# A change to a kernel

A Trainium2 kernel in Tile. Each change is traced through the code before it is run; then its result is given, and at the end why.

## The inputs

From the reference program:

~~~python
kernel_name = 'mk_adj_preln_d4_adj_64_d51e58'
~~~

The reference program's inputs, by name, type and shape:

~~~text
x: float32 [16, 1024, 64]
adj: float32 [16, 1024, 1024]
nodemask: bool [16, 1024]
L0_gnn_kernel: float32 [64, 64]
L1_gnn_W: float32 [64, 256]
L1_gnn_b: float32 [64]
L2_gnn_W1: float32 [64, 128]
L2_gnn_b1: float32 [128]
L2_gnn_W2: float32 [128, 64]
L2_gnn_b2: float32 [64]
L3_gnn_weight: float32 [64, 64]
L3_gnn_bias: float32 [64]
~~~

## The kernel

This version passes the check below. Parts that the changes do not touch are left out, as marked.

~~~python
import heapq
from contextlib import ExitStack
import numpy as np
import concourse.bass as bass
import concourse.tile as tile
from concourse import mybir
from concourse.bass import ds
from concourse.masks import make_identity
F32 = mybir.dt.float32
F16 = mybir.dt.float16
BF16 = mybir.dt.bfloat16
F8 = mybir.dt.float8e4
# ... lines 13 to 19 left out
P = 128
N = 1024
T = N // P
HT = T // 2
F = 64
H = 128
K = 16
TG = 2
E = 8
# ... lines 29 to 35 stand in the diff
    "_1": dict(u=2, h2=2, prod_sb=2, ft_sb=2),
    "_b": dict(agg=1, ft_sb=1, hid=1, u=1, prod_sb=1),
}
ROW_BUFS = 5
PASSES = 3
PERIOD = 556.0
LATER = dict(
    graph=-2633.0, rank=-1721.0, lists=-2501.0, table=1920.0, layer1=351.0, sort=377.0, out=1952.0, const=-512.0
# ... lines 44 to 51 left out
def packed():
    parts = [(r, s, k) for s in range(T) for k, r in enumerate(rows_of(s)) if r < P]
    out = []
    for r, s, k in sorted(parts, reverse=True):
        for g in out:
            at = sum(x[3] for x in g)
            if at + r <= P:
                g.append((s, k, at, r))
                break
        else:
            out.append([(s, k, 0, r)])
    return out
def regular(some, n, k):
    out = []
    while some:
        best = None
        for size in range(1, len(some) + 1):
            if some[0] + size - 1 not in some:
                break
            for period in range(size, n):
                if size > 1 and (
                    n % period or any((some[0] + d) % period + size > period for d in (0, k))
# ... lines 74 to 76 left out
                while all(some[0] + many * period + i in some for i in range(size)):
                    many += 1
                if best is None or size * many > best[1] * best[3]:
                    best = some[0], size, period, many
            if best is None or size > best[1] * best[3]:
                best = some[0], size, size, 1
        first, size, period, many = best
        taken = [first + m * period + i for m in range(many) for i in range(size)]
        some = [i for i in some if i not in taken]
        out.append(best)
    return out
def blocks(v, at, d):
    first, size, period, many = at
    first += d
    if many == 1:
        return v[:, :, first : first + size, :]
    if size == 1:
        return v[:, :, first : first + (many - 1) * period + 1 : period, :]
    v = v.rearrange("p g (m q) f -> p g m q f", q=period)
    return v[:, :, first // period : first // period + many, first % period :, :][
        :, :, :, 0:size, :
# ... lines 98 to 104 left out
def over_features(v):
    return v.unsqueeze(2).to_broadcast([v.shape[0], v.shape[1], F])
def tops(x):
    axes = "abcd"[: len(x.shape) - 1]
    names = " ".join(axes)
    v = x.bitcast(BF16).rearrange(f"{names} (f two) -> {names} f two", two=2)
    return v[(slice(None),) * len(x.shape) + (1,)]
def by_row(index):
    return index.apply(lambda ap: bass.IndirectOffsetOnAxis(ap=ap, axis=0))
def over_tiles(v):
    return v.unsqueeze(1).to_broadcast([v.shape[0], T, v.shape[1]])
def _sizes(side, known):
    axes, inside = [], None
    for word in side.replace("(", " ( ").replace(")", " ) ").split():
        if word == "(":
            inside = []
        elif word == ")":
            axes.append(inside)
            inside = None
        elif inside is None:
            axes.append([word])
        else:
            inside.append(word)
    return axes
def rearranged(shape, pattern, known):
    left, right = (_sizes(x, known) for x in pattern.split("->"))
    known = dict(known)
    for n, names in zip(shape, left):
# ... lines 133 to 136 left out
class Noted:
    def __init__(self, base, shape, make, dtype=None):
        self.base, self.shape, self.make = base, tuple(shape), make
        self.dtype = dtype or base.dtype
    def view(self, shape, f, dtype=None):
        return Noted(self.base, shape, lambda: f(self.make()), dtype or self.dtype)
    def bitcast(self, dtype):
        size = mybir.dt.size
        n = self.shape[-1] * size(self.dtype) // size(dtype)
        return self.view((*self.shape[:-1], n), lambda t: t.bitcast(dtype), dtype)
    def __getitem__(self, key):
        shape = np.broadcast_to(np.int8(0), self.shape)[key].shape
        return self.view(shape, lambda t: t[key])
    def rearrange(self, pattern, **known):
        shape = rearranged(self.shape, pattern, known)
        return self.view(shape, lambda t: t.rearrange(pattern, **known))
    def unsqueeze(self, axis):
        shape = self.shape[:axis] + (1,) + self.shape[axis:]
        return self.view(shape, lambda t: t.unsqueeze(axis))
    def to_broadcast(self, shape):
        return self.view(shape, lambda t: t.to_broadcast(shape))
    def apply(self, f):
        return self.view(self.shape, f)
class Base:
    def __init__(self, dtype, psum=False, room=None, loose=False):
        self.dtype, self.psum, self.room, self.loose = dtype, psum, room, loose
        self.tile, self.writers, self.readers, self.users = None, [], [], []
class PlanPool:
    def __init__(self, plan, pool, bufs, psum):
        self.plan, self.pool, self.bufs, self.psum = plan, pool, bufs, psum
        self.rooms = {}
    def tile(self, shape, dtype, name, tag=None, bufs=None):
        tag = tag or name
        bufs = bufs or self.bufs
        room = self.rooms.setdefault(tag, [])
        base = Base(dtype, self.psum, (room, len(room), bufs))
        room.append(base)
        def make():
            if base.tile is None:
                base.tile = self.pool.tile(list(shape), dtype, name=name, tag=tag, bufs=bufs)
            return base.tile
        return Noted(base, shape, make)
# ... lines 179 to 190 stand in the diff
        base = Base(dtype, loose=loose)
        return Noted(base, tile.shape, lambda: tile)
    def note(self, engine, op, args, kw):
        s = Step()
        s.at, s.engine, s.f, s.args, s.kw = len(self.steps), engine, op, args, kw
        outs = [kw["out"] if "out" in kw else args[0]]
        if kw.get("accum_out") is not None:
            outs.append(kw["accum_out"])
# ... lines 199 to 208 stand in the diff
        for x in outs:
            if not isinstance(x, Noted) or x.base.loose:
                continue
            b = x.base
            for r in b.readers:
# ... lines 214 to 216 left out
            if b.room and not b.users:
                room, n, bufs = b.room
                if n >= bufs:
                    for u in room[n - bufs].users:
                        wait(u, True)
                if n:
                    wait(room[n - 1].users[0], False)
        for x in ins:
            x.base.readers.append(s)
            x.base.users.append(s)
        for x in outs:
            if isinstance(x, Noted) and not x.base.loose:
                b = x.base
                if b.readers:
                    b.writers, b.readers = [], []
                b.writers.append(s)
                b.users.append(s)
        after.pop(s, None)
        s.after = list(after.items())
        self.steps.append(s)
    def listed(self, links, want):
        left, ready = [0] * len(self.steps), [0.0] * len(self.steps)
        start, done = [0.0] * len(self.steps), []
        for after in links:
            for n, _ in after:
                left[n] += 1
        engine = [self.ENGINES.index(s.engine) for s in self.steps]
        wait, now = ([[] for _ in self.ENGINES] for _ in range(2))
        free = [0.0] * len(self.ENGINES)
        for i, n in enumerate(left):
            if not n:
                heapq.heappush(wait[engine[i]], (0.0, want[i], i))
        while len(done) < len(self.steps):
            best = None
            for e, at in enumerate(free):
                while wait[e] and wait[e][0][0] <= at:
# ... lines 253 to 255 left out
                if t is not None and (best is None or t < best[0]):
# ... lines 257 to 261 left out
            done.append(i)
            for n, lag in links[i]:
                ready[n] = max(ready[n], end + lag)
                left[n] -= 1
                if not left[n]:
                    heapq.heappush(wait[engine[n]], (ready[n], want[n], n))
        return start, done
    def order(self):
        steps = self.steps
        on, back = ([[] for _ in steps] for _ in range(2))
        alone = [0.0] * len(steps)
        for s in steps:
            for a, ends in s.after:
                if ends:
# ... lines 276 to 278 left out
                on[a.at].append((s.at, lag))
                back[s.at].append((a.at, lag))
                if a.batch == s.batch:
                    t = alone[a.at] + (a.cost + a.land if ends else 0.0)
                    alone[s.at] = max(alone[s.at], t)
        want = [alone[s.at] + s.batch * PERIOD + LATER[s.stage] for s in steps]
        best = None
        for n in range(PASSES):
            start, done = self.listed(on, want)
            length = max(t + s.cost + s.land for t, s in zip(start, steps))
            if best is None or length < best[0]:
# ... lines 290 to 303 left out
class PlanEngine:
    def __init__(self, plan, name):
        self.plan, self.name = plan, name
    def __getattr__(self, op):
        return lambda *args, **kw: self.plan.note(self.name, op, args, kw)
def cost(engine, op, out, ins, kw):
    size = {id(x): int(np.prod(x.shape[1:])) for x in (out, *ins)}
    n = max(size.values())
    wide = [x for x in (out, *ins) if isinstance(x, Noted) and size[id(x)] > 1]
# ... lines 313 to 319 stand in the diff
        n = size[id(out)]
        if op == "transpose":
            return (0.068 if narrow else 0.13), 0.25
        if any(getattr(x, "dtype", None) in (BF16, F16, F8) for x in (*wide, *kw.values())):
            return max(0.06, n * 0.235e-3), 0.25
        return max(0.215, n * 1.84e-3), 0.25
    if engine == "scalar":
        pointers = sum(
            not isinstance(kw.get(x, 0), (int, float)) for x in ("scale", "bias")
        )
        more = 0.1 if kw.get("accum_out") is not None else 0.0
# ... lines 331 to 334 left out
    if op == "bn_stats":
        return 0.067 + 1.03e-3 * size[id(ins[0])], 0.1
# ... lines 337 to 340 left out
    if op in ("tensor_scalar", "tensor_copy") and not psum:
        more = 0.05 if any(size[id(x)] == 1 for x in ins) else 0.0
# ... lines 343 to 346 left out
class Phased:
    def __init__(self, kernel, pool):
        self.kernel, self.pool = kernel, pool
    def tile(self, shape, dtype, name, tag=None, **kw):
        return self.pool.tile(shape, dtype, name=name, tag=(tag or name) + self.kernel.phase, **kw)
class Kernel:
    phase = ""
    def __init__(self, tc, ins, out):
        self.tc, self.nc, self.ins, self.out = tc, tc.nc, ins, out
        self.B = ins["x"].shape[0]
    def constants(self, pool, work, psum):
        nc, ins = self.nc, self.ins
        ident = pool.tile([P, P], F32, name="ident")
        make_identity(nc, ident)
        ident_bf = pool.tile([P, P], BF16, name="ident_bf")
        nc.vector.tensor_copy(ident_bf, ident)
        off_diag = pool.tile([P, P], BF16, name="off_diag")
        nc.vector.tensor_scalar(off_diag, ident, -1.0, 1.0, ALU.mult, ALU.add)
        self.ident, self.ident_bf, self.off_diag = ident, ident_bf, off_diag
        io = work.tile([P, N], I32, name="io")
        nc.gpsimd.iota(io, pattern=[[-1, N]], base=N, channel_multiplier=0)
        self.keys = pool.tile([P, N], F16, name="keys")
        nc.vector.tensor_copy(self.keys, io)
        ik = work.tile([P, K], I32, name="ik")
# ... lines 371 to 374 left out
        nc.vector.memset(self.eps, 1e-5)
        self.ones = pool.tile([P, 1], F32, name="ones")
        nc.vector.memset(self.ones, 1.0)
        wbd = pool.tile([P, 6, P], F32, name="wbd")
        nc.vector.memset(wbd, 0.0)
# ... lines 380 to 386 stand in the diff
            )
        for k in range(4):
            ps = psum.tile([P, F], F32, name="ps", tag="tr")
            nc.tensor.transpose(ps, wd[:, k].rearrange("o h f -> o (h f)"), ident[0:F, 0:F])
            nc.vector.tensor_copy(wbd[0:F, 1 + k, 0:F], ps[0:F])
# ... lines 392 to 402 left out
        self.bias = {}
        for name in ("L1_gnn_b", "L2_gnn_b2", "L3_gnn_bias"):
            t = pool.tile([P, F], F32, name=f"bias_{name}")
            nc.sync.dma_start(
                out=t, in_=ins[name].rearrange("(o f) -> o f", o=1).to_broadcast([P, F])
# ... lines 408 to 414 stand in the diff
            for n in range(3):
                part = work.tile([1, F], BF16, name=f"bias_part{n}")
                nc.vector.tensor_copy(part, rest)
                nc.sync.dma_start(out=t[n : n + 1, :], in_=part)
                if n < 2:
                    left = work.tile([1, F], F32, name=f"bias_left{n}")
                    nc.vector.tensor_tensor(left, rest, part, ALU.subtract)
                    rest = left
            self.bias_parts[name] = t
        rows = self.B * T
        m8 = work.tile([rows, P], ins["nodemask"].dtype, name="m8")
        nc.sync.dma_start(out=m8, in_=ins["nodemask"].rearrange("b (t p) -> (b t) p", p=P))
        mf = work.tile([rows, P], F32, name="mf")
        nc.vector.tensor_copy(mf, m8)
        ps = psum.tile([P, rows], F32, name="ps_m", tag="tr")
        nc.tensor.transpose(ps, mf, ident[0:rows, 0:rows])
# ... lines 431 to 435 left out
    def counted(self, pool, work, name, shape, pattern, base=0, step=0, dtype=F32):
        n = int(np.prod(shape))
        io = work.tile([P, n], I32, name=f"{name}_i")
        view = io if len(pattern) == 1 else io.rearrange(
            "p (a b) -> p a b", b=pattern[-1][1]
        )
        self.nc.gpsimd.iota(view, pattern=pattern, base=base, channel_multiplier=step)
        out = pool.tile([P, *shape], dtype, name=name)
        flat = out if len(shape) == 1 else out.rearrange("p a b -> p (a b)")
        self.nc.vector.tensor_copy(flat, io)
        return out
    def sorted_constants(self, pool, work, psum):
# ... lines 448 to 459 left out
        io = work.tile([P, N], I32, name="numbers_i", tag="io")
        nc.gpsimd.iota(io, pattern=[[1, N]], base=0, channel_multiplier=0)
        nc.vector.tensor_copy(self.numbers[:, 0:N], io)
        nc.vector.memset(self.numbers[:, N : N + E], 4.0 * N)
        d = self.counted(work, work, "col_row", [P], [[1, P]], step=-1)
        self.upper = pool.tile([P, P], BF16, name="upper")
        nc.vector.tensor_scalar(self.upper, d, 0.0, None, ALU.is_gt)
        self.classes = self.counted(pool, work, "classes", [C], [[1, C]])
        self.starts = self.counted(pool, work, "starts", [T + 1], [[P, T + 1]])
        kv = self.counted(work, work, "kv", [T * C], [[-1, T], [T, C]])
        w = T * C
        ps = psum.tile([w, P], F32, name="kvt", tag="tr")
        nc.tensor.transpose(ps, kv, self.ident)
        kvt = work.tile([w, 1], F32, name="kvt_sb")
        nc.vector.tensor_copy(kvt, ps[:, 0:1])
        self.before = pool.tile([w, w], BF16, name="before")
        nc.vector.tensor_scalar(self.before, kv[0:w, :], kvt, None, ALU.is_lt)
        d = self.counted(work, work, "col_past", [3 * P], [[1, 3 * P]], base=-P, step=-1)
# ... lines 478 to 481 left out
        node = self.counted(work, work, "node_of", [HT, 2], [[P, HT], [HT * P, 2]], step=1)
        self.given = pool.tile([P, self.B * T, 2], F16, name="given")
        for b in range(self.B):
            nc.vector.tensor_copy(
                self.given[:, b * T : (b + 1) * T, 0], node.rearrange("p a b -> p (a b)")
            )
        nc.vector.tensor_copy(self.given[:, :, 1], self.mask)
        place = self.counted(work, work, "place_of", [T], [[P, T]], step=1)
# ... lines 490 to 497 left out
        for k, r in enumerate(ROWS):
# ... lines 499 to 516 left out
    def pool(self, ctx, name, bufs, space=None):
# ... lines 518 to 526 left out
        def pool(what, bufs, space=None):
# ... lines 528 to 530 left out
        self.p_x = pool("x", 1)
        self.p_sort = pool("sort", 2 if deep else 1)
# ... lines 533 to 538 left out
    def feat(self, name, tag, bufs):
        if self.phase:
            tag, bufs = name, FAST_BUFS[self.phase][name]
        return self.p_x.tile([P, T, F], F32, name=name, tag=tag, bufs=bufs)
# ... lines 543 to 546 left out
    def factor(self, name="factor"):
        return self.feat(name, "factor", 4)
# ... lines 549 to 562 left out
        nc.scalar.activation(sd, var, AF.Sqrt, bias=self.eps, scale=1.0 / F)
# ... lines 564 to 572 left out
        ps = self.ps_prod.tile([P, HT * P], F32, name="prod")
# ... lines 574 to 591 left out
    def times(self, ps, ft, n, start=True, stop=True, one_group=False):
# ... lines 593 to 601 left out
        ps = self.ps_node.tile([P, T, F], F32, name="node")
# ... lines 603 to 608 left out
        ps = self.ps_node.tile([P, HT * P], F32, name="featm", tag="node")
# ... lines 610 to 615 left out
    def sorted_slots(self, cur, n, inner, other, p=1):
        nc = self.nc
        while p < n:
            k = p
            while k >= 1:
# ... lines 621 to 623 left out
                lo = 0 if k == p else k * inner
# ... lines 625 to 630 left out
                x0, x1 = mid[0][:, :, :, 0, :], mid[0][:, :, :, 1, :]
# ... lines 632 to 652 left out
        at = self.p_at.tile([P, T, N], F32, name="at")
# ... lines 654 to 712 left out
    def neighbours(self, nbs, rems, over, key_all=None):
        nc = self.nc
        first = self.p_small.tile([P, T, K], F32, name="first")
        for t in range(T):
# ... lines 717 to 727 left out
            rest = self.p_m.tile([P, N], F16, name="rest")
# ... lines 729 to 740 left out
        count = self.p_small.tile([P, T], F32, name="count")
        nc.vector.tensor_reduce(count, valid[:, :, 0 : K - 1], AX.X, ALU.add)
        weights = self.p_small.tile([P, T, K], F32, name="weights")
# ... lines 744 to 748 left out
    def quantiles(self, h, idx, weights, table):
        nc = self.nc
        agg = self.activations("agg")
        for g in range(T // TG):
# ... lines 753 to 755 left out
            av = a.rearrange("p (t k f) -> p t k f", t=TG, f=F)
# ... lines 757 to 784 left out
    def marked(self, pool, name, flags, n):
# ... lines 786 to 791 left out
        for at in range(0, width, 8):
# ... lines 793 to 798 left out
        where = pool.tile([1, order.shape[1]], I32, name=f"{name}_where")
# ... lines 800 to 808 left out
        ps = psum.tile([1, n], F32, name=f"{name}_any", tag="tr")
        nc.tensor.matmul(ps, lhsT=self.ones, rhs=over, start=True, stop=True)
# ... lines 811 to 813 left out
    def sort_all(self, h, key_all, over, agg):
        nc, tc = self.nc, self.tc
        with tc.tile_pool(name="all", bufs=1) as pool:
# ... lines 817 to 823 left out
            io = pool.tile([P, N], I32, name="ranks_i")
# ... lines 825 to 828 left out
            where, many = self.marked(pool, "slots", flags, T)
            many = nc.values_load(many[0:1, 0:1], min_val=0, max_val=T)
            with tc.For_i(0, many) as i:
# ... lines 832 to 837 left out
                count = pool.tile([P, 1], F32, name="count_n")
                nc.vector.tensor_reduce(count, near, AX.X, ALU.add)
                nc.vector.tensor_scalar(count, count, -1.0, None, ALU.add)
                weights = pool.tile([P, N], F32, name="weights_n")
# ... lines 842 to 865 left out
    def redo(self):
        nc, tc = self.nc, self.tc
        with ExitStack() as ctx:
# ... lines 869 to 871 left out
            batch = pool.tile([1, self.B], F32, name="batch_flags")
# ... lines 873 to 875 left out
            where, many = self.marked(pool, "batches", batch, self.B)
# ... lines 877 to 888 left out
        def pool(what, bufs, space=None):
            made = self.pool(ctx, f"fast_{what}", bufs, space)
            return Phased(self, PlanPool(self.plan, made, bufs, space is PSUM))
        self.plan = Plan(self.nc)
# ... lines 893 to 895 left out
        self.p_x = pool("x", 1)
        self.p_u = pool("u", 1)
        self.p_f = pool("f", 3)
        self.p_sort = pool("sort", 1)
        self.ps_tr = pool("ps_tr", 2, PSUM)
        self.ps = pool("ps", 1, PSUM)
# ... lines 902 to 905 left out
    def bank(self, kind, shape=(P, T, F)):
        return self.ps.tile(shape, F32, name=kind, tag="node" if self.phase == "_0" else kind)
    def fast_graph(self, b):
        nc = self.nc
        at = self.p_at.tile([P, T, N], F8, name="at")
# ... lines 911 to 931 left out
    def by_degree(self, b, n1, found):
# ... lines 933 to 949 left out
        ps = self.ps_tr.tile([P, HT * P], F32, name="ranks", tag="tr")
        flat = ps[:, 0:w]
        ps = flat.rearrange("p (s c) -> p s c", s=T)
# ... lines 953 to 956 left out
        rank = p.tile([P, T], F32, name="rank")
# ... lines 958 to 988 left out
        ps = self.ps_tr.tile([P, HT * P], F32, name="sorted", tag="tr")
        ps = ps[:, 0 : T * PAY].rearrange("p (s c) -> p s c", s=T)
# ... lines 991 to 1004 left out
    def dilated(self, b, near, meta):
        nc = self.nc
        p = self.p_small
        node = meta[:, 1, :]
# ... lines 1009 to 1035 left out
        for lo, hi, first in ((0, 2, 0), (2, T + 1, 1)):
# ... lines 1037 to 1078 left out
        nc.vector.tensor_scalar(base, node[:, 0:1], FAR + float(b * N * N), None, ALU.add)
        where = p.tile([P, 2], U32, name="where")
        nc.vector.scalar_tensor_tensor(
            where, which, float(N), base.to_broadcast([P, 2]), ALU.mult, ALU.add
        )
        both = p.tile([2 * DILATED, 1], U32, name="both")
        for n in range(2):
            nc.sync.dma_start(
                out=both[n * DILATED : (n + 1) * DILATED, :], in_=where[0:DILATED, n : n + 1]
# ... lines 1088 to 1090 left out
        nc.gpsimd.indirect_dma_start(
# ... lines 1092 to 1094 left out
            in_offset=by_row(both),
# ... lines 1096 to 1105 left out
        near_h = self.p_lists.tile([P, T + 1, E], F16, name="near_h", bufs=3)
        nc.vector.tensor_scalar(near_h, near, float(N), None, ALU.min)
        self_idx = self.p_lists.tile([P, T], U32, name="self_idx")
        nc.vector.tensor_scalar(self_idx, node, float(N), None, ALU.min)
# ... lines 1110 to 1129 left out
        nc.scalar.activation(dist, dist, AF.Relu, bias=self.quarter, scale=-0.25)
        part = dist.rearrange("p (n s) k -> p n (s k)", n=3)
        weights = self.p_lists.tile([P, T, K], F32, name="weights")
        flat = weights.rearrange("p s k -> p (s k)")
        nc.vector.scalar_tensor_tensor(flat, part[:, 1], 2.0, part[:, 0], ALU.mult, ALU.add)
        nc.vector.tensor_tensor(flat, flat, part[:, 2], ALU.add)
        return idx, near_h, self_idx, weights
    def own(self, idx, s):
        return idx[:, 0:2, :].rearrange("p g e -> p (g e)") if s == 0 else idx[:, s + 1, :]
    def gather(self, out, table, index):
        self.nc.gpsimd.indirect_dma_start(
# ... lines 1141 to 1143 left out
            in_offset=by_row(index),
        )
    def fast_quantiles(self, table, lists):
        nc = self.nc
        idx, near, self_idx, weights = lists
# ... lines 1149 to 1162 stand in the diff
            empty += [k for q, k in places if q == s and k > len(rows)]
            while empty:
                av, group, k = places[s, empty[0]]
                many = 1
                while many < len(empty) and places[s, empty[many]][1:] == (group, k + many):
                    many += 1
                nc.scalar.copy(
                    av[:, group, k : k + many, :],
# ... lines 1171 to 1173 left out
        ps = self.bank("moved")
        for g, group in enumerate(shared):
            for n, (s, k, at, r) in enumerate(group):
                nc.tensor.matmul(
# ... lines 1178 to 1181 left out
                    stop=n == len(group) - 1,
                )
        shared_idx = self.p_lists.tile([P, len(shared)], U32, name="shared_idx")
        nc.scalar.copy(shared_idx, ps[:, 0, 0 : len(shared)])
        pieces = [(g, *x) for g, group in enumerate(shared) for x in group]
        staged = {}
        for first in range(0, len(pieces), T):
            ps = self.bank("moved")
            some = pieces[first : first + T]
            for n, (g, s, k, at, r) in enumerate(some):
                rows = sum(x[3] for x in shared[g])
                if g not in staged:
                    staged[g] = self.p_lists.tile([P, F], F32, name=f"staged{g}", bufs=1)
# ... lines 1195 to 1197 left out
                    lhsT=self.shift[0:rows, P + at : P + at + r],
                    rhs=staged[g][0:rows, :],
                    start=True,
                    stop=True,
                )
# ... lines 1203 to 1210 stand in the diff
                for k, r in enumerate(rows):
# ... lines 1212 to 1245 stand in the diff
        where = list(where)
        while p < n:
            k = p
            while k >= 1:
                lo = 0 if k == p else k
                low = [
                    i
                    for c in range(0, n, 2 * p)
                    for i in range(c + lo, min(c + 2 * p - lo, n - k))
                    if (i - c - lo) % (2 * k) < k
                ]
                alike = {}
                for i in low:
                    alike.setdefault((where[i], where[i + k]), []).append(i)
                for (x0, x1), some in alike.items():
                    for at in regular(some, n, k):
                        x = blocks(views[x0], at, 0), blocks(views[x1], at, k)
                        y = blocks(views[1 - x0], at, 0), blocks(views[1 - x1], at, k)
                        for out, op in zip(y, (ALU.min, ALU.max)):
                            nc.vector.tensor_tensor(out, *x, op)
                for i in low:
                    where[i], where[i + k] = 1 - where[i], 1 - where[i + k]
                k //= 2
            p *= 2
        return where
    def parts(self, x):
        nc = self.nc
        rest = self.p_u.tile([P, T, F], F32, name="rest")
        lo = self.p_u.tile([P, T, F], BF16, name="lo")
        yield tops(x)
        nc.vector.tensor_tensor(rest, x, tops(x), ALU.subtract)
        yield tops(rest)
        nc.vector.tensor_tensor(lo, rest, tops(rest), ALU.subtract)
        yield lo
    def fast_product(self, at, u, plus_self, more=None):
        nc = self.nc
        ps = self.bank("prod", (P, HT * P))
        for n, part in enumerate(self.parts(u)):
# ... lines 1284 to 1296 left out
        out = self.factor("prod_sb").rearrange("p s f -> p (s f)")
        nc.scalar.copy(out, ps)
        return out
    def add_turned(self, ps, x):
        for q in range(HT):
            self.nc.tensor.matmul(
                ps[:, q * P : (q + 1) * P],
                lhsT=x[:, 2 * q : 2 * q + 2, :].rearrange("p h f -> p (h f)"),
                rhs=self.ident,
# ... lines 1306 to 1308 left out
    def unsorted(self, agg, h, meta):
        nc = self.nc
        parts = list(self.parts(agg))
        ps = self.bank("prod", (P, HT * P))
        for s in range(T):
# ... lines 1314 to 1317 left out
            for n, part in enumerate(parts):
# ... lines 1319 to 1328 left out
        out = self.factor("ft_sb").rearrange("p s f -> p (s f)")
# ... lines 1330 to 1332 left out
        at, rs, nbs, rems = self.graph(b, mask)
        return (at, rs, *self.neighbours(nbs, rems, over, key_all))
    def to_table(self, b, at, rs, product, table):
# ... lines 1336 to 1347 left out
        d1 = self.p_small.tile([P, T], F32, name="d1")
# ... lines 1349 to 1356 left out
        ps = self.ps_node.tile([P, T, F], F32, name="node")
# ... lines 1358 to 1360 left out
        x1 = self.residual("x1")
# ... lines 1362 to 1370 left out
        ps = self.ps_node.tile([P, T, F], F32, name="node")
# ... lines 1372 to 1374 left out
        nc.vector.tensor_tensor(x2, x2, over_tiles(self.bias["L1_gnn_b"]), ALU.add)
        acc = self.ps_acc.tile([P, T, F], F32, name="acc")
        for k in range(1, 4):
            pt = product(at, u, True)
            self.times(acc, pt, 1 + k, start=k == 1, stop=k == 3, one_group=True)
            if k < 3:
                ps = self.node_major(pt)
                u = self.factor("u")
                nc.vector.tensor_tensor(u, ps, over_features(d11), ALU.mult)
        y = self.scratch("y")
        nc.vector.tensor_tensor(y, acc, over_features(d1), ALU.mult)
# ... lines 1386 to 1395 left out
    def to_output(self, b, at, mask, product, x2, ot):
        nc = self.nc
        ps = self.ps_node.tile([P, T, F], F32, name="node")
        for half in range(2):
            pm = self.ps_prod.tile([H, HT * P], F32, name="prod")
            nc.tensor.matmul(pm, lhsT=self.w1[:, half, :], rhs=ot, start=True, stop=True)
            hid = self.factor("hid").rearrange("p s f -> p (s f)")
            nc.scalar.activation(hid, pm, AF.Relu, bias=self.b1)
# ... lines 1404 to 1412 left out
        nc.vector.tensor_tensor(y, ps, over_tiles(self.bias["L2_gnn_b2"]), ALU.add)
# ... lines 1414 to 1417 left out
        u = self.factor("u")
        self.relu_scaled(u, xc, rstd)
        pt = product(at, u, False)
        ps = self.ps_node.tile([P, T, F], F32, name="node")
# ... lines 1422 to 1424 left out
        nc.vector.tensor_tensor(x4, x4, over_tiles(self.bias["L3_gnn_bias"]), ALU.add)
        for half in range(2):
            nc.scalar.dma_start(out=nodes(self.out[ds(b, 1)], half), in_=x4[:, half::2, :])
    def layers(self, b, mask, graph, redo):
        at, rs, idx, weights = graph
        table = self.p_dram.tile([N, F], F32, name="table")
        x2, h = self.to_table(b, at, rs, self.product, table)
        agg = self.quantiles(h, idx, weights, table)
        self.sort_all(h, *redo, agg)
        self.nc.vector.tensor_tensor(agg, agg, h, ALU.add)
        self.to_output(b, at, mask, self.product, x2, self.feature_major(agg))
    def fast_normed(self, n, x, *factors):
# ... lines 1437 to 1447 left out
        nc.scalar.activation(sd, var, AF.Sqrt, bias=self.eps, scale=1.0 / F)
# ... lines 1449 to 1453 left out
        for m, f in enumerate(factors):
            if f is None:
                out.append((rstd, base))
                continue
            sc = p.tile([P, T], F32, name=f"sc{n}_{m}")
            nc.vector.tensor_tensor(sc, rstd, f, ALU.mult)
            bs = p.tile([P, T], F32, name=f"bs{n}_{m}")
            nc.vector.tensor_tensor(bs, base, f, ALU.mult)
# ... lines 1462 to 1472 stand in the diff
            lhsT=self.ones_bf[0:3, :],
            rhs=self.bias_parts[name].unsqueeze(1).to_broadcast([3, T, F]),
# ... lines 1475 to 1483 stand in the diff
        nc.vector.tensor_scalar(rs, rs, 1.0, None, ALU.add)
        nc.vector.tensor_scalar(root, rs, 1e-30, None, ALU.max)
        nc.scalar.activation(root, root, AF.Sqrt)
        d0 = self.p_small.tile([P, T], F32, name="d0")
        nc.vector.reciprocal(d0, root)
        nc.vector.tensor_scalar(rs, rs, 0.0, None, ALU.is_gt)
        nc.vector.tensor_tensor(d0, d0, rs, ALU.mult)
        d1 = self.p_small.tile([P, T], F32, name="d1")
        nc.vector.tensor_scalar(root, root, 1e-7, None, ALU.add)
        nc.vector.reciprocal(d1, root)
        d11 = self.p_small.tile([P, T], F32, name="d11")
        nc.vector.tensor_tensor(d11, d1, d1, ALU.mult)
        norm, = self.fast_normed(0, x, d0)
        u = self.factor("u")
        self.by_node(u, x, AF.Relu, *norm)
        pt = self.fast_product(at, u, True)
        ps = self.bank("node")
        self.times(ps, pt, 0)
        self.by_node(ps, ps, AF.Relu, d0)
        nc.vector.tensor_tensor(x, x, ps, ALU.add)
        self.phase, self.plan.stage = "_1", "layer1"
        norm, = self.fast_normed(0, x, root)
        u = self.factor("u")
        self.by_node(u, x, AF.Relu, *norm)
        ps = self.bank("node", (P, HT * P))
        for q in range(HT):
            pair = u[:, 2 * q : 2 * q + 2, :].rearrange("p h f -> p (h f)")
            nc.tensor.transpose(ps[:, q * P : (q + 1) * P], pair, self.ident)
        gt = self.factor("ft_sb").rearrange("p s f -> p (s f)")
        nc.scalar.copy(gt, ps)
        ps = self.bank("node")
        self.times(ps, gt, 4)
        for k in range(3, 0, -1):
            u = self.factor("u")
            self.by_node(u, ps, AF.Copy, d11)
            pt = self.fast_product(at, u, True, (self.wbd[:, k, :], gt))
            ps = self.bank("node")
            for q in range(HT):
# ... lines 1522 to 1530 stand in the diff
        for half in range(2):
            nc.scalar.dma_start(
                out=nodes(table[0:N, :].rearrange("(o n) f -> o n f", o=1), half),
                in_=h[:, half::2, :],
            )
        return x, h
    def fast_to_output(self, b, at, x, ot):
        nc = self.nc
        ps = self.bank("node")
        self.biased(ps, "L2_gnn_b2")
        for half in range(2):
            pm = self.bank("prod", (H, HT * P))
            nc.tensor.matmul(pm, lhsT=self.w1[:, half, :], rhs=ot, start=True, stop=True)
            hid = self.factor("hid").rearrange("p s f -> p (s f)")
            nc.scalar.activation(hid, pm, AF.Relu, bias=self.b1)
# ... lines 1546 to 1553 left out
        mask = self.mask[:, b * T : (b + 1) * T]
        self.by_node(ps, ps, AF.Copy, mask)
        nc.vector.tensor_tensor(x, x, ps, ALU.add)
        norm, = self.fast_normed(1, x, None)
        u = self.factor("u")
        self.by_node(u, x, AF.Relu, *norm)
# ... lines 1560 to 1567 stand in the diff
        if isinstance(x, Noted):
            return x.make()
        if isinstance(x, dict):
            return {k: self.made(v) for k, v in x.items()}
        return x
    def fast(self, const, more, work):
        nc, plan = self.nc, self.plan
        self.overs = [
            plan.fixed(self.over[:, b * T : (b + 1) * T], F32) for b in range(self.B)
        ]
        self.tables = [
            plan.fixed(self.p_tables.tile([N + 1, F], F32, name=f"table{n}"), F32)
            for n in range(3)
        ]
        self.nc = plan
        plan.stage, self.phase = "const", "_g"
        self.constants(const, work, self.ps_tr)
        self.sorted_constants(more, work, self.ps_tr)
        done = {}
        def first(b):
            plan.batch, plan.stage, self.phase = b, "graph", "_g"
            at, n1, found = self.fast_graph(b)
            plan.stage = "rank"
            near, meta = self.by_degree(b, n1, found)
            plan.stage = "lists"
            lists = self.dilated(b, near, meta)
            self.phase, plan.stage = "_0", "table"
# ... lines 1595 to 1597 left out
        def second(b):
            plan.batch, plan.stage, self.phase = b, "sort", "_b"
            at, table, lists, meta, x, h = done.pop(b)
            agg = self.fast_quantiles(table, lists)
            plan.stage = "out"
            ot = self.unsorted(agg, h, meta)
            self.fast_to_output(b, at, x, ot)
        first(0)
        for b in range(self.B):
            if b + 1 < self.B:
                first(b + 1)
            second(b)
        self.phase, self.nc = "", nc
        with self.tc.manual_schedule():
            plan.issue()
        for name in ("ident", "ident_bf", "off_diag", "keys", "ranks", "eps", "ones", "wbd", "w1",
                     "w2", "b1", "bias", "mask"):
            setattr(self, name, self.made(getattr(self, name)))
    def run(self):
        tc = self.tc
        with ExitStack() as ctx:
            const = ctx.enter_context(tc.tile_pool(name="const", bufs=1))
            self.p_tables = self.pool(ctx, "tables", 1, DRAM)
            with ExitStack() as inner:
                more = self.pool(inner, "more_const", 1)
                work = self.pool(inner, "cwork", 1)
                self.over = const.tile([P, self.B * T], F32, name="over")
                self.fast_pools(inner)
                self.fast(*[PlanPool(self.plan, x, 1, False) for x in (const, more, work)])
            self.redo()
_INS = [
    "x", "adj", "nodemask", "L0_gnn_kernel", "L1_gnn_W", "L1_gnn_b", "L2_gnn_W1", "L2_gnn_b1",
    "L2_gnn_W2", "L2_gnn_b2", "L3_gnn_weight", "L3_gnn_bias",
]
def kernel(**inputs):
# ... lines 1633 to 1636 left out
    for name in _INS:
# ... lines 1638 to 1641 left out
        aps[name] = nc.dram_tensor(
            f"in_{name}_dram", a.shape, mybir.dt.from_np(a.dtype), kind="ExternalInput"
        ).ap()
    out = nc.dram_tensor("out_0_dram", inputs["x"].shape, F32, kind="ExternalOutput").ap()
# ... lines 1646 to 1649 left out
~~~

## The check

Each version is built for the chip and then run in the instruction-level simulator with its race detector on. The run must end, and the outputs must be finite and agree with the reference within bounds. A version can fail by a data race, a semaphore race, a deadlock, NaN or inf, wrong values, a read of memory that it has not written, or a refusal by the build. The simulator fills memory that was never written with NaN and refuses most reads of bytes that still belong to an earlier tile. Tile gives a tile its slot at its first write; tiles of one tag take their slots in the order in which the code first writes them, while other ready work may be reordered; a deadlock over slots is found when the kernel is built. The race detector takes semaphore waits and drains, with what follows from them, as order. Queue order serves between TensorE's matmuls and transposes, except in the row-tile case below; on another engine it does not order a compute instruction's write after an earlier compute instruction's read, whatever the distance. It also counts as data races, when nothing orders them, two engines on one PSUM bank and 32-partition quadrant, reads included; two matmuls from different row tiles of one tiling mode into one bank and quadrant; and two Pool instructions in which different Q7 cores both read or both write the same 16 partitions, the cores being counted from each operand's start partition. A wait on an engine's compute instruction covers its earlier compute instructions. Most reads of SBUF or PSUM bytes last written under another tensor's name are refused, padding included.

## Change 1, to the kernel above

~~~diff
--- before.py
+++ after.py
@@ -29,7 +29,7 @@
 C = 16
 ROWS = (1024, 976, 848, 640, 452, 280, 160, 86, 42, 26, 16, 10, 8, 6, 4)
 DILATED = 16
-WIDTHS = ((0, 1, 8, 2), (1, 3, 8, 1), (3, 5, 6, 1), (5, 8, 4, 1))
+WIDTHS = ((8, (0, 0, 1, 2)), (6, (3, 4)), (4, (5, 6, 7)))
 PAY = E + 3
 FAST_BUFS = {
     "_0": dict(u=1, prod_sb=1),
@@ -179,12 +179,14 @@
 class Step:
     __slots__ = (
         "at", "engine", "f", "args", "kw", "cost", "land", "after", "batch", "stage", "start", "end",
+        "group",
     )
 class Plan:
     ENGINES = ("tensor", "vector", "scalar", "gpsimd", "sync")
     CROSS = 0.07
     def __init__(self, nc):
         self.nc, self.steps, self.batch, self.stage = nc, [], 0, None
+        self.group = None
         for e in self.ENGINES:
             setattr(self, e, PlanEngine(self, e))
     def fixed(self, tile, dtype, loose=False):
@@ -199,10 +201,11 @@
         ins = [x for x in (*args, *kw.values()) if isinstance(x, Noted)]
         ins = [x for x in ins if not any(x is o for o in outs)]
         s.cost, s.land = cost(engine, op, outs[0], ins, kw)
-        s.batch, s.stage = self.batch, self.stage
+        s.batch, s.stage, s.group = self.batch, self.stage, self.group
         after = {}
         def wait(step, ends):
-            after[step] = after.get(step, False) or ends
+            if s.group is None or step.group is not s.group:
+                after[step] = after.get(step, False) or ends
         for x in ins:
             for w in x.base.writers:
                 wait(w, True)
@@ -313,7 +316,7 @@
     narrow = all(x.dtype in (BF16, F16) for x in wide)
     psum = any(x.base.psum for x in wide)
     if op == "indirect_dma_start":
-        return 1.4, 1.5 if out.shape[-1] < N else 3.5
+        return 1.33, 1.5 if out.shape[-1] < N else 3.5
     if op == "dma_start":
         return 2.0 if n == N else 0.6, 2.1
     if engine == "tensor":
@@ -380,7 +383,7 @@
         for n, w in ((0, ins["L0_gnn_kernel"]), (5, ins["L3_gnn_weight"])):
             nc.sync.dma_start(out=wbd[0:F, n, 0:F], in_=w)
             nc.scalar.dma_start(out=wbd[F:P, n, F:P], in_=w)
-        wd = work.tile([F, 4, 2, F], F32, name="wd")
+        wd = work.tile([F, 4, 2, F], F32, name="wd", tag="io")
         for h in range(2):
             nc.sync.dma_start(
                 out=wd[:, :, h, :], in_=ins["L1_gnn_W"].rearrange("o (k f) -> o k f", f=F)
@@ -408,7 +411,7 @@
             )
             self.bias[name] = t
         self.bias_parts = {}
-        for name in ("L2_gnn_b2", "L3_gnn_bias"):
+        for name in ("L1_gnn_b", "L2_gnn_b2", "L3_gnn_bias"):
             rest = work.tile([1, F], F32, name="bias_rest")
             nc.sync.dma_start(out=rest, in_=ins[name].rearrange("(o f) -> o f", o=1))
             t = pool.tile([3, F], BF16, name=f"parts_{name}")
@@ -1149,14 +1152,14 @@
         agg = self.activations("agg")
         shared = packed()
         sorts, places = [], {}
-        for lo, hi, n, halves in WIDTHS:
-            count = (hi - lo) * halves
-            a = self.p_sort.tile([P, count * n * F], F32, name=f"a{lo}", bufs=2)
-            sorts.append((lo, hi, n, halves, count, a))
+        for n, tiles in WIDTHS:
+            count = len(tiles)
+            a = self.p_sort.tile([P, count * n * F], F32, name=f"a{n}", bufs=2)
+            sorts.append((n, tiles, a))
             av = a.rearrange("p (g k f) -> p g k f", g=count, f=F)
-            for s in range(lo, hi):
-                for k in range(n * halves):
-                    places[s, k] = av, (s - lo) * halves + k // n, k % n
+            for g, s in enumerate(tiles):
+                for k in range(n):
+                    places[s, n * (g - tiles.index(s)) + k] = av, g, k
         for s in range(T):
             rows = rows_of(s)
             empty = [k for k, r in enumerate(rows) if r < P]
@@ -1203,8 +1206,8 @@
             for n, (g, s, k, at, r) in enumerate(some):
                 av, group, i = places[s, k]
                 nc.scalar.copy(av[0:r, group, i, :], ps[0:r, n, :])
-        for lo, hi, n, halves, count, a in sorts:
-            for s in range(lo, hi):
+        for n, tiles, a in sorts:
+            for s in sorted(set(tiles)):
                 rows = rows_of(s)
                 av, group, i = places[s, len(rows)]
                 self.gather(av[:, group, i, :], table, self_idx[:, s : s + 1])
@@ -1212,34 +1215,47 @@
                     if r == P:
                         av, group, i = places[s, k]
                         self.gather(av[:, group, i, :], table, self.own(idx, s)[:, k : k + 1])
-        for lo, hi, n, halves, count, a in sorts:
+        for n, tiles, a in sorts:
+            count = len(tiles)
             size = count * n * F
-            b = self.p_sort.tile([P, 16 * F], F32, name="b")[:, 0:size]
+            b = self.p_sort.tile([P, 32 * F], F32, name="b")[:, 0:size]
             views = [x.rearrange("p (g k f) -> p g k f", g=count, f=F) for x in (a, b)]
-            where = self.in_order(views, n, [0] * n)
-            if halves > 1:
-                whole = [x.rearrange("p (g k f) -> p g k f", g=1, f=F) for x in (a, b)]
-                where = self.in_order(whole, halves * n, where * halves, n)
+            where = [self.in_order(views, n, [0] * n)] * count
+            twice = tiles.count(tiles[0])
+            if twice == 2:
+                whole = [
+                    x[:, 0 : 2 * n * F].rearrange("p (g k f) -> p g k f", g=1, f=F)
+                    for x in (a, b)
+                ]
+                first = self.in_order(whole, 2 * n, where[0] + where[1], n)
+                where[0:2] = first[0:n], first[n : 2 * n]
             ov = views[1]
-            w = weights[:, lo:hi, 0 : halves * n].rearrange("p s (g k) -> p (s g) k", k=n)
-            for g in range(count):
+            self.plan.group = object()
+            for g, s in enumerate(tiles):
                 for k in range(n):
-                    x = views[where[(g % halves) * n + k]]
+                    rank = n * (g - tiles.index(s)) + k
                     nc.scalar.activation(
-                        ov[:, g, k, :], x[:, g, k, :], AF.Copy, scale=w[:, g, k : k + 1]
+                        ov[:, g, k, :],
+                        views[where[g][k]][:, g, k, :],
+                        AF.Copy,
+                        scale=weights[:, s, rank : rank + 1],
                     )
+            self.plan.group = None
             left = n
-            while left > 1:
+            while left > 2:
                 k = left // 2
-                last = left == 2 and halves == 1
-                out = agg[:, lo:hi, :] if last else ov[:, :, 0:k, :]
                 x0, x1 = ov[:, :, 0:k, :], ov[:, :, left - k : left, :]
-                if last:
-                    x0, x1 = ov[:, :, 0, :], ov[:, :, 1, :]
-                nc.vector.tensor_tensor(out, x0, x1, ALU.add)
+                nc.vector.tensor_tensor(x0, x0, x1, ALU.add)
                 left -= k
-            if halves > 1:
-                nc.vector.tensor_tensor(agg[:, lo, :], ov[:, 0, 0, :], ov[:, 1, 0, :], ALU.add)
+            if twice == 2:
+                both = ov[:, 0, 0:2, :]
+                nc.vector.tensor_tensor(both, both, ov[:, 1, 0:2, :], ALU.add)
+                nc.vector.tensor_tensor(agg[:, tiles[0], :], ov[:, 0, 0, :], ov[:, 0, 1, :], ALU.add)
+            rest = tiles[twice if twice == 2 else 0 :]
+            g = count - len(rest)
+            nc.vector.tensor_tensor(
+                agg[:, rest[0] : rest[-1] + 1, :], ov[:, g:, 0, :], ov[:, g:, 1, :], ALU.add
+            )
         return agg
     def in_order(self, views, n, where, p=1):
         nc = self.nc
@@ -1462,11 +1478,13 @@
             out.append((sc, bs))
         return out
     def by_node(self, out, x, func, scale, bias=None):
+        self.plan.group = object()
         for s in range(T):
             more = {} if bias is None else dict(bias=bias[:, s : s + 1])
             self.nc.scalar.activation(
                 out[:, s, :], x[:, s, :], func, scale=scale[:, s : s + 1], **more
             )
+        self.plan.group = None
     def biased(self, ps, name):
         self.nc.tensor.matmul(
             ps,
@@ -1475,9 +1493,17 @@
             start=True,
             stop=False,
         )
+    def added(self, ps, x, stop=False):
+        self.nc.tensor.matmul(
+            ps.rearrange("p s f -> p (s f)"),
+            lhsT=self.ident,
+            rhs=x.rearrange("p s f -> p (s f)"),
+            start=False,
+            stop=stop,
+        )
     def fast_to_table(self, b, at, rs, table):
         nc = self.nc
-        x = self.p_x.tile([P, T, F], F32, name="x", bufs=6)
+        x = self.p_x.tile([P, T, F], F32, name="x", bufs=5)
         for half in range(2):
             nc.sync.dma_start(out=x[:, half::2, :], in_=nodes(self.ins["x"][b : b + 1], half))
         root = self.p_small.tile([P, T], F32, name="root")
@@ -1522,9 +1548,13 @@
                 nc.tensor.transpose(
                     ps[:, 2 * q : 2 * q + 2, :], pt[:, q * P : (q + 1) * P], self.ident
                 )
-        self.by_node(ps, ps, AF.Copy, d1)
-        nc.vector.tensor_tensor(x, x, over_tiles(self.bias["L1_gnn_b"]), ALU.add)
-        nc.vector.tensor_tensor(x, x, ps, ALU.add)
+        y = self.factor("u")
+        self.by_node(y, ps, AF.Copy, d1)
+        ps = self.bank("node")
+        self.biased(ps, "L1_gnn_b")
+        self.added(ps, x)
+        self.added(ps, y, stop=True)
+        nc.scalar.copy(x, ps)
         norm, = self.fast_normed(1, x, None)
         h = self.activations("h2")
         self.by_node(h, x, AF.Relu, *norm)
@@ -1560,8 +1590,9 @@
         pt = self.fast_product(at, u, False)
         ps = self.bank("node")
         self.biased(ps, "L3_gnn_bias")
+        self.added(ps, x)
         self.times(ps, pt, 5, start=False, one_group=True)
-        nc.vector.tensor_tensor(x, x, ps, ALU.add)
+        nc.scalar.copy(x, ps)
         for half in range(2):
             nc.sync.dma_start(out=nodes(self.out[b : b + 1], half), in_=x[:, half::2, :])
     def made(self, x):
~~~

### Trace

1. Inventory, in diff order.
 - `WIDTHS` merges tile 0's two halves and tiles 1 and 2 into one width-8 sort.
 - `Step.group` and `Plan.group` are added, and `note.wait` drops edges between steps of one group.
 - The indirect DMA cost becomes 1.33.
 - `wd` takes tag `io`.
 - `L1_gnn_b` joins `bias_parts`.
 - `a{n}`, `places` and `b` (32*F) are reshaped in `fast_quantiles`. The weighting there becomes one group for each width and the add tree changes.
 - `by_node` becomes one group.
 - `added` is new (fp32 identity matmul into the bank). `x` goes to 5 buffers.
 - The ends of layer 1 and layer 3 accumulate in PSUM and copy to `x`.

2. Do the new widths hold every slot? For tile 0, `ROWS` has 15 entries, plus the self slot, giving 16 = 2·8. Tile 1 has 7 rows + self = 8. Tile 2 has 6 + 1 = 7 of 8. Tiles 3 and 4 have 5 + 1 and 4 + 1 of 6. Tiles 5, 6 and 7 have 3 + 1, 3 + 1 and 2 + 1 of 4. `places[s, n * (g - tiles.index(s)) + k]` gives s=0, g=1, k=0 key 8, and s=1, g=2, k=0 key 0. The indexing is sound.

3. Merge of tile 0. `whole` covers elements 0 to 2·8·64−1, which is groups 0 and 1. `where[0] + where[1]` has 16 entries, and groups 2 and 3 keep the first sort's positions. The weight index `rank` is 8+k for g=1 and k for g=2, which matches. Add tree: 8→4→2, then tile 0 adds `both`, then the final pair. For width 6: left 6, k=3, left 3; k=1 adds slot 2 into slot 0, left 2. For width 4: 4→2. `rest` is (1, 2), g=2; for the others g=0. The sums are complete.

4. Space. `b` grows from 16·64·4 = 4096 to 8192 bytes per buffer. The old `a0` and `a1` were 4096 each, and `a8` is 8192, so equal. `x` loses 2048, and `wd` (2048) shares the `io` tag. Net growth is small against the whole, and the full total cannot be formed from the printed lines.

5. `added`: lhsT is a [128,128] fp32 identity, rhs is [128,512] fp32, and the output is 512 fp32 = 2 KiB, one bank. The Trainium skill's PSUM page limits a matmul output to one bank and has the first matmul clear the bits. `biased` has `start=True` over all T·F = 512 columns, and the later ones have `start=False`. Legal, and the values are x + y + bias. `scalar.copy(x, ps)` reads `ps` after the matmul that read `x`, and the `x` reader edge is ungrouped and kept.

6. `bias_parts["L1_gnn_b"]` is written in the loop before `fast_to_table` reads it, with the same three-part split as the others. No fault found here.

7. The group rule: `if s.group is None or step.group is not s.group`. Is an edge lost that mattered? The bookkeeping is unchanged: `if b.readers: b.writers, b.readers = [], []`, then `b.writers.append(s)`. The reader append comes first, so a step that reads and writes one base clears every earlier writer, itself included as a reader.

8. Non-in-place case, `by_node(u, x, ...)`: act 0 waits for `x.writers`, and `u.writers = [act0]`. Act 1 reads `x`, whose writers are still those outside the group, and so waits for them. Data order holds. The slot wait sits under `if b.room and not b.users`, so only act 0 carries it, and act 1 has no edge to act 0. This is a weaker hazard: act 1 may be listed ahead of the old tile's last user.

9. In-place case, kept by the change: `self.by_node(ps, ps, AF.Relu, d0)`. `out[:, s, :]` and `x[:, s, :]` are separate `Noted` objects, so the input filter `x is o` does not remove the read.
 - Act 0: waits for the `times` matmuls. Then readers = [act0] is cleared and writers = [act0].
 - Act 1: `x.base.writers` = [act0], same group, dropped. `b.readers` is empty. `b.users` is not empty, so no slot edge. Its only edge is to the writers of `d0`.
 - Acts 2 to 7: the same, each seeing only its predecessor.
 Lines 214 to 216 are left out, but any base list they walk holds only a group member by then.

10. Does anything else hold act 1 back? `listed` counts `left[n]` only from these links and picks any ready step. It has no first-in order per engine. The matmuls in `times(ps, pt, 0)` come after norm, `u`, the three-part product and its copy, all later than `d0`. With `self.ScalarE` work sparse there, act 1 becomes ready first and is listed before the matmul. Correction to that wording: the engine is the plan's `scalar` entry, and no such attribute exists. The ordering of `Plan.issue` itself is not printed; it is taken to follow the list made by `order`.

11. The mask case is stronger: `self.by_node(ps, ps, AF.Copy, mask)`. `mask` is a constant, so acts 1 to 7 of every batch depend on nothing else. They are ready near the start, and any idle moment of the scalar engine takes them.

12. What follows for slots. `self.ps = pool("ps", 1, PSUM)`, and phase `_0` gives all kinds the tag `node`, so `prod` and `node` share one slot. Act 1 of the L0 `node` tile makes and first writes that tile once `d0` is ready, which is before `u` and hence before `prod`'s first matmul. The slot then belongs to `node` until its last user. That includes `times(ps, pt, 0)`, which needs `pt`, a copy of `prod`, which needs the slot. This is a cycle.

13. The same in phase `_b`: batch 1's L2 act 1 for tag `node_b` can precede batch 0's L2 act 0 in the scalar queue. It needs the single slot, which batch 0's tile releases only after its act 0, queued behind. `plan.issue()` runs under `manual_schedule()`, which keeps each engine's written order, so this cycle cannot resolve either.

14. `fast_quantiles` group: acts whose `where[g][k]` is 1 also read and write `b`. They clear `b`'s writers, so later acts that read `b` lose the edge to the sort's VectorE steps. If issued early they would read unsorted values. This is a second-rank fault giving wrong values or unwritten reads.

15. Ranking. The early in-place activation also reads PSUM that its matmul has not written, which a run would show as an unwritten read. The slot cycle of step 12 is met earlier, because it is found when the kernel is built. The forecast is a deadlock over the one-buffer `node` slot, with an unwritten read as the next candidate.

Verdict before the run: it deadlocks (chance of passing: 12 in 100).

### Result

The version deadlocked.

~~~text
DeadlockException: Deadlock detected!
Tile prod_653 (needed by I-654, InstMatmult from kernel.py::306) is waiting for a slot of tag 'node_0' of pool 'fast_ps' (bufs=1); all of that tag's slots are held by node_499.
If the tiles on a line above must be live at the same time, raise bufs= for their tag or give some of them another tag.
  line 1677, in kernel: with tile.TileContext(nc) as tc:
~~~

## Trying a fix

Step 12, through step 9's lost edges: `node_499` is the early-written tile in the one `node_0` slot (bufs=1) of `fast_ps`, and `prod_653`, for matmul I-654, is the waiter. Every group member needs its group's outside waits, and later steps need every member as a writer.

~~~diff
--- before.py
+++ after.py
@@ -207,4 +207,7 @@
             if s.group is None or step.group is not s.group:
                 after[step] = after.get(step, False) or ends
+        if s.group is not None and self.steps and self.steps[-1].group is s.group:
+            for step, ends in self.steps[-1].after:
+                wait(step, ends)
         for x in ins:
             for w in x.base.writers:
@@ -232,5 +235,8 @@
                 b = x.base
                 if b.readers:
-                    b.writers, b.readers = [], []
+                    b.writers = [
+                        w for w in b.writers if s.group is not None and w.group is s.group
+                    ]
+                    b.readers = []
                 b.writers.append(s)
                 b.users.append(s)
~~~

Members of a group are noted consecutively, so each inherits its predecessor's outside waits, slot waits included, and none can take `node_0` ahead of the matmuls. Keeping mates in `writers` makes a later reader wait for all eight activations, not only the last. No tile grows. What remains is what the deadlock may have hidden: the new PSUM sums and the merged sorts, whose printed arithmetic holds. Chance of passing: 77 in 100.

The patched version passed the check.

The run confirms that the `node_0` deadlock is gone; the patched version was not run on a chip. The patch cures the fault and keeps the groups, giving up early starts inside them. The second hunk was not tested alone, so its need is not proven. "Every group member needs its group's outside waits" is too wide: the patch hands a member only the waits of members noted before it, and in a weighting group those can be more than its own operands ask. "all eight activations" fits `by_node`; the three weighting groups in `fast_quantiles` have 32, 12 and 12.

## Why change 1 failed

The rule is in the code. Apart from `want` and engine time, `listed` holds a step back only by the edges that `note` records, so an edge dropped inside a group takes with it every wait that only the skipped step carried. Before the change, activation 1 waited for activation 0, and so for the matmuls and for the slot.

On a chip. The build stops while the instructions are being ordered, so no program exists and nothing reaches a chip.

The trace in hindsight. The forecast was right. Step 9 decided it, and step 12 followed it to the shared slot that the message names.

Step 9's "any base list" is too wide: `b.users` still holds the `times` matmuls, while `b.readers` is empty and `b.writers` holds only a group member. Step 10's "`self.ScalarE` work" names an attribute that does not exist, and the step corrects it to the plan's `scalar` engine.

Step 2's row counts recompute from `ROWS`, but `rows_of` is not printed. Step 10 took the behaviour of `Plan.issue` on trust, and lines 253 to 255 and 257 to 261 of `listed` are also left out.

The message fits step 12 in its tag, its holder and its waiter; that an early activation wrote `node_499` first is read from the code, and the patched run agrees with it. Step 8's early slot use, step 13's `node_b` cycle, step 14's lost sort edges and step 15's unwritten read were not shown by a run. In the patched version each member takes over the outside waits of the member noted just before it. That covers step 8's case too, where the activation reads another tile, whatever lines 214 to 216 do.

To carry over. When a hand-written scheduler drops edges between members of a group, check that later members still get every outside wait that only a skipped member carried: the slot wait where the group first writes a tile, and the producer where members work in place, above all where one single-buffer tag serves several kinds of tile.
